# A change to a kernel

A Trainium2 kernel in raw Bass. Each change is traced through the code before it is run; then its result is given, and at the end why.

## The inputs

From the reference program:

~~~python
kernel_name = 'mk_xattn_seq_d2_seqx_r4_06a0a1'
~~~

The reference program's inputs, by name, type and shape:

~~~text
x: float32 [8, 100, 512]
ctx_2048: float32 [8, 361, 512]
mask_BxS2_bf1: bool [8, 361]
L0_xattn_ln1_scale: float32 [512]
L0_xattn_ln1_offset: float32 [512]
L0_xattn_wq1: float32 [512, 2048]
L0_xattn_bq1: float32 [2048]
L0_xattn_wk1: float32 [512, 2048]
L0_xattn_bk1: float32 [2048]
L0_xattn_wv1: float32 [512, 2048]
L0_xattn_bv1: float32 [2048]
L0_xattn_wo1: float32 [2048, 512]
L0_xattn_bo1: float32 [512]
L0_xattn_bias_k1: float32 [1, 1, 16, 128]
L0_xattn_bias_v1: float32 [1, 1, 16, 128]
L0_xattn_ln2_scale: float32 [512]
L0_xattn_ln2_offset: float32 [512]
L0_xattn_wq2: float32 [512, 2048]
L0_xattn_bq2: float32 [2048]
L0_xattn_wk2: float32 [512, 2048]
L0_xattn_bk2: float32 [2048]
L0_xattn_wv2: float32 [512, 2048]
L0_xattn_bv2: float32 [2048]
L0_xattn_wo2: float32 [2048, 512]
L0_xattn_bo2: float32 [512]
L0_xattn_bias_k2: float32 [1, 1, 16, 128]
L0_xattn_bias_v2: float32 [1, 1, 16, 128]
L0_xattn_ln_mlp_scale: float32 [512]
L0_xattn_ln_mlp_offset: float32 [512]
L0_xattn_w_fc1: float32 [512, 2048]
L0_xattn_b_fc1: float32 [2048]
L0_xattn_w_fc2: float32 [2048, 512]
L0_xattn_b_fc2: float32 [512]
L1_xattn_ln1_w: float32 [512]
L1_xattn_ln1_b: float32 [512]
L1_xattn_q_w: float32 [512, 512]
L1_xattn_q_b: float32 [512]
L1_xattn_k_w: float32 [512, 512]
L1_xattn_k_b: float32 [512]
L1_xattn_v_w: float32 [512, 512]
L1_xattn_v_b: float32 [512]
L1_xattn_cproj_w: float32 [512, 512]
L1_xattn_cproj_b: float32 [512]
L1_xattn_ln2_w: float32 [512]
L1_xattn_ln2_b: float32 [512]
L1_xattn_fc_w: float32 [512, 2048]
L1_xattn_fc_b: float32 [2048]
L1_xattn_proj_w: float32 [2048, 512]
L1_xattn_proj_b: float32 [512]
~~~

## The kernel

This version passes the check below. Parts that the changes do not touch are left out, as marked.

~~~python
import itertools
from contextlib import ExitStack
import concourse.bass as bass
from concourse import mybir
ALU = mybir.AluOpType
ACT = mybir.ActivationFunctionType
F32 = mybir.dt.float32
F32R = mybir.dt.float32r
U8 = mybir.dt.uint8
P = 128
BATCH, LQ, LK, D = 8, 100, 361, 512
NB = BATCH // 2
ROWS = NB * LQ
# ... lines 14 to 29 left out
NG = 12
# ... lines 31 to 34 left out
PB = 3
# ... lines 36 to 52 left out
def column_table():
    at, n = {}, 0
    for name, rows in COLUMNS:
        at[name] = n
        n += rows
    return at
def stage_of(G):
    return (G // 3) % 2, (G // 3) // 2
def heads(G):
    return GROUP_HEADS[G % 3] if 0 <= G < NG else 0
# ... lines 63 to 73 left out
TILES = [(G, b, j) for G in range(NG) for b in range(NB) for j in range(tiles_of(G))]
TILE = {tile: n for n, tile in enumerate(TILES)}
UNITS = [(G, b, c, k) for G in range(NG) for b in range(NB) for c in range(DC) for k in range(passes(G))]
UNIT = {unit: n for n, unit in enumerate(UNITS)}
NT, NU = len(TILES), len(UNITS)
NH = sum(heads(G) for G in range(NG))
def last_tile(G, b=NB - 1):
    return TILE[G, b, tiles_of(G) - 1] + 1
def last_unit(G, b=NB - 1, c=DC - 1):
    return UNIT[G, b, c, passes(G) - 1] + 1
def projections(G):
    now, before = heads(G), heads(G - 1)
    items = []
    extra = 0
    for h in range(now):
        items.append(("q", G, h))
        if h >= 2:
            items.append(("e", G, extra))
            extra += 1
    if before:
        items.append(("v", G - 1, 0))
    while extra < now:
        items.append(("e", G, extra))
        extra += 1
    for s in range(max(now, before)):
        if s + 1 < before:
# ... lines 100 to 107 stand in the diff
for items_ in PROJ:
    for kind_, G_, h_ in items_:
        if kind_ in "qv":
            PROJ_OUT.append((kind_, G_, h_, 0))
        elif kind_ == "k":
            PROJ_OUT += [(kind_, G_, h_, c_) for c_ in range(DC)]
PROJ_AT = {key: n for n, key in enumerate(PROJ_OUT)}
PROJ_HIGH = list(itertools.accumulate(key[0] != "v" for key in PROJ_OUT))
HEAD_AT = {("v", G, h): sum(heads(g) for g in range(G)) + h for G in range(NG) for h in range(heads(G))}
def proj_after(G):
    return sum(len([1 for key in PROJ_OUT if key[:2] in (("q", g), ("k", g), ("v", g - 1))]) for g in range(G + 1))
def sum_step(G, b, c, k):
    n = tiles_of(G)
    return n * (b + 1) + LAG + (c if n == 4 else [0, 0, 1, 1, 2, 2, 3, 4][2 * c + k])
def group_steps(G):
    return sum_step(G, NB - 1, DC - 1, passes(G) - 1) + 1
def sums_at(G, i):
    return [(b, c, k) for b in range(NB) for c in range(DC) for k in range(passes(G)) if sum_step(G, b, c, k) == i]
def natural_step(G, b, c):
    return sum_step(G, b - 1, c, passes(G) - 1) + 2
def naturals_at(G, i):
# ... lines 129 to 139 left out
def job_list():
    jobs = [(-1, n, item) for n, item in enumerate(item for items in PROJ for item in items if item[0] != "e")]
    def add(due, *key):
        jobs.append((due, len(jobs), key))
# ... lines 144 to 165 left out
FIRST_JOB = [sum(len([1 for item in items if item[0] != "e"]) for items in PROJ[:G]) for G in range(NG + 2)]
# ... lines 167 to 170 left out
    return key[0] in "ko" or key[0] == "b" and key[1] % NF > 0 or key[0] == "a" and key[1] % NF > 2
# ... lines 172 to 177 left out
def build(nc, T, out):
# ... lines 179 to 186 left out
    p_dram = nc.dram_tensor("p_rows", [NB * NG, BROWS], F32, kind="Internal").ap()
    e_dram = nc.dram_tensor("e_rows", [NG, 2, NB * BROWS], F32, kind="Internal").ap()
    q_dram = nc.dram_tensor("q_parts", [BATCH, P, 2, 4, LQ], F32, kind="Internal").ap()
    with ExitStack() as ctx:
        place = {"next": 16512}
        def sb(name, shape, dt, at=None, skip=0):
            size = 4 if dt != U8 else 1
            for s in shape[1:]:
                size *= s
            if at is None:
                where = place["next"]
                place["next"] += (size + 31) // 32 * 32
            else:
                where = at + skip
            place[name] = where
            assert where + size <= 229344, (name, where + size)
# ... lines 203 to 218 left out
        p0_col = sb("p0_col", [P, 20], F32)
# ... lines 220 to 225 left out
        nmax, denom, rden, eps = stat[:, 0:4], stat[:, 4:8], stat[:, 8:12], stat[:, 12:13]
# ... lines 227 to 232 left out
        HT = [hT0, hT1]
        ln_q = [sb("ln_q0", [P, DC, ROWS], F32, place["hT"]), sb("ln_q1", [P, DC, ROWS], F32, place["pT"], 19200)]
        ln_c = [sb("ln_c0", [P, DC, ROWS], F32, place["hT"], 4 * DC * ROWS),
                sb("ln_c1", [P, DC, ROWS], F32, place["pT"], 19200 + 4 * DC * ROWS)]
        part = [sb("part0", [P, MB, 2, ROWS], F32R, place["pT"]),
                sb("part1", [P, MB, 2, ROWS], F32R, place["QU"], 25600)]
        gtmp = [sb("gtmp0", [P, MB, ROWS], F32, place["pT"], 8 * MB * ROWS),
                sb("gtmp1", [P, MB, ROWS], F32, place["QU"])]
        w1 = sb("w1", [P, 4, 2, D], F32R, place["ctxN"] - 4096)
        w1_raw = sb("w1_raw", [P, 4, 2, D], F32, place["ctxN"] - 4096)
        mask_u8 = sb("mask_u8", [P, 2, 364], U8, place["p0_all"], 3200)
        q3 = sb("q3", [3 * HD1, 2, HG, 4 * LQ], F32R, place["QU"])
        k3 = sb("k3", [3 * HD1, 2, HG, LT], F32R, place["QU"], 12800)
        v1 = sb("v1", [P, 2, 2, TC * D], F32R, place["QU"], 25600)
        kw = sb("kw", [P, 4, 2, D], F32R, place["QU"], 50176)
        kw_raw = sb("kw_raw", [P, 4, 2, D], F32, place["QU"], 50176)
        kT = sb("kT", [P, 2, 2, LT], F32R, place["QU"], 66560)
        pT1 = sb("pT1", [P, 2, 2, TC * ROWS], F32R, place["pT"])
        prob1 = sb("prob1", [P, PB, PW], F32, place["prob"])
        mask_off = sb("mask_off", [P, 2, LT], F32, place["e_rows"])
# ... lines 253 to 259 stand in the diff
        ACC = [2, 3, 4, 7]
        UP_BANK = [[0, 1, 6], [0, 1, 5]]
        K1_BANK, X1_BANK, A1_BANK = 0, 1, 6
        T1_BANK = [4, 7]
        class S:
            pass
        def sem(name):
            return ctx.enter_context(nc.semaphore(name))
        S.cols_in = sem("cols_in")
        S.ident_cleared = sem("ident_cleared")
        S.ident_ready = sem("ident_ready")
        S.mean_ready = sem("mean_ready")
        S.prob_cleared = sem("prob_cleared")
        S.strip_cleared = sem("strip_cleared")
        S.extra_a = sem("extra_a")
        S.extra_ready = sem("extra_ready")
        S.eps_ready = sem("eps_ready")
        S.w_hi = sem("w_hi")
        S.wb_hi = sem("wb_hi")
        S.w_ready = sem("w_ready")
        S.proj_mm = sem("proj_mm")
        S.proj_hi = sem("proj_hi")
        S.proj_done = sem("proj_done")
        S.e_mm = sem("e_mm")
        S.e_copied = sem("e_copied")
        S.e_out = sem("e_out")
        S.e_in = sem("e_in")
        S.e_ready = sem("e_ready")
        S.e_put = sem("e_put")
        S.oc_mm = sem("oc_mm")
        S.s_mm = sem("s_mm")
        S.t_mm = sem("t_mm")
        S.u_mm = sem("u_mm")
        S.o_mm = sem("o_mm")
        S.nm_ready = sem("nm_ready")
        S.exp_ready = sem("exp_ready")
        S.rden_ready = sem("rden_ready")
        S.p_ready = sem("p_ready")
        S.pt_hi = sem("pt_hi")
        S.pt_lo = sem("pt_lo")
        S.p0_copied = sem("p0_copied")
        S.u_hi = sem("u_hi")
        S.u_lo = sem("u_lo")
        S.v_hi = sem("v_hi")
        S.v_lo = sem("v_lo")
        S.x_add = sem("x_add")
        S.ln_sum = sem("ln_sum")
        S.ln_mean = sem("ln_mean")
        S.ln_cent = sem("ln_cent")
        S.ln_sq = sem("ln_sq")
        S.ln_ss = sem("ln_ss")
        S.ln_var = sem("ln_var")
        S.ln_std = sem("ln_std")
        S.ln_rstd = sem("ln_rstd")
        S.ln_cs = sem("ln_cs")
        S.ln_y = sem("ln_y")
        S.ln_hi = sem("ln_hi")
        S.ln_lo = sem("ln_lo")
        S.up_mm = sem("up_mm")
        S.dn_mm = sem("dn_mm")
        S.m_mm = sem("m_mm")
        S.m_gelu = sem("m_gelu")
        S.m_hi = sem("m_hi")
        S.m_lo = sem("m_lo")
        S.m_add = sem("m_add")
        S.q1_mm = sem("q1_mm")
        S.q1_hi = sem("q1_hi")
        S.q1_lo = sem("q1_lo")
        S.mask_a = sem("mask_a")
        S.mask_ready = sem("mask_ready")
        S.k1_mm = sem("k1_mm")
        S.k1_hi = sem("k1_hi")
        S.k1_lo = sem("k1_lo")
        S.v1_mm = sem("v1_mm")
        S.v1_hi = sem("v1_hi")
        S.v1_lo = sem("v1_lo")
        S.s1_mm = sem("s1_mm")
        S.nm1_ready = sem("nm1_ready")
        S.exp1_ready = sem("exp1_ready")
        S.rden1_ready = sem("rden1_ready")
        S.p1_ready = sem("p1_ready")
        S.p1_act = sem("p1_act")
        S.t1_mm = sem("t1_mm")
        S.pt1_hi = sem("pt1_hi")
        S.pt1_lo = sem("pt1_lo")
        S.a_mm = sem("a_mm")
        S.y_hi = sem("y_hi")
        S.y_lo = sem("y_lo")
        S.at_in = sem("at_in")
        S.k1_out = [sem(f"k1_out{k}") for k in range(2)]
        S.k3_in = [sem(f"k3_in{k}") for k in range(2)]
        S.k1w_in = sem("k1w_in")
        S.k1w_hi = sem("k1w_hi")
        S.k1w_lo = sem("k1w_lo")
        S.v1w_in = sem("v1w_in")
        S.v1w_hi = sem("v1w_hi")
        S.v1w_lo = sem("v1w_lo")
        S.c_mm = sem("c_mm")
        S.c_add = sem("c_add")
        S.cT_hi = sem("cT_hi")
        S.cT_lo = sem("cT_lo")
        S.cN_hi = sem("cN_hi")
        S.cN_lo = sem("cN_lo")
        S.cN_last = sem("cN_last")
        S.x0_in = [sem(f"x0_in{k}") for k in range(2)]
        S.table_a = sem("table_a")
        S.x_in = [sem(f"x_in{k}") for k in range(2)]
        S.w_in = [sem(f"w_in{k}") for k in range(STAGE)]
        S.ctxT_in = [sem(f"ctxT_in{k}") for k in range(2)]
        S.ctx_saved = [sem(f"ctx_saved{k}") for k in range(2)]
        S.ctxN_in = [sem(f"ctxN_in{k}") for k in range(DC)]
        S.p0_out = [sem(f"p0_out{b}") for b in range(NB)]
        S.p0_in = [sem(f"p0_in{b}") for b in range(NB)]
        S.mask_in = [sem(f"mask_in{k}") for k in range(2)]
        S.qs_out = [sem(f"qs_out{k}") for k in range(2)]
        S.qm_in = [sem(f"qm_in{k}") for k in range(2)]
        S.out_saved = [sem(f"out_saved{k}") for k in range(2)]
# ... lines 377 to 386 left out
        def released(key):
            kind = key[0]
            if kind in "qv":
                return S.proj_mm, PROJ_AT[kind, key[1], key[2], 0] + 1
            if kind == "k":
                return S.proj_mm, PROJ_AT[kind, key[1], key[2], DC - 1] + 1
# ... lines 393 to 401 left out
        def source_of(key):
            kind = key[0]
            if kind in "qkvo":
                return T["w" + kind][stage_of(key[1])[1], first_head(key[1]) + key[2]]
            if kind in "ab":
                return T["f" + kind][key[1] // NF, key[1] % FF]
            return T[kind][key[-1]]
        def hT_c(hT, p_, c):
            return hT[:, p_, c * ROWS:(c + 1) * ROWS]
        def x_c(half, c):
            return xT[:, half, c * ROWS:(c + 1) * ROWS]
        def by_batch(t):
            return t.rearrange("p (b n) -> p b n", b=NB)
        def qu_head(p_, c, h):
            return by_batch(QU[:, p_, c])[:, :, h * LQ:(h + 1) * LQ]
        def q_head(p_, h):
            return by_batch(qT[:, p_])[:, :, h * LQ:(h + 1) * LQ]
        def tile_columns(G, b, j):
            return b * BROWS + j * tile_rows(G), b * BROWS + (j + 1) * tile_rows(G)
        def extra_strip(G, h):
            layer, n = stage_of(G)[1], 2 * MAXH
# ... lines 423 to 429 stand in the diff
            return bank[T_BANK[n % 2]][:, 0:TC * tile_rows(TILES[n][0])].rearrange("p (t n) -> p t n", t=TC)
        def sum_bank(G, b, c, k):
            first, last = pass_columns(G, k)
            return bank[U_BANK[UNIT[G, b, c, k] % 2]][:, 0:last - first]
        def sum_part(G, b, c, k, p_):
            first, last = pass_columns(G, k)
            return QU[:, p_, c, b * BROWS + first:b * BROWS + last]
        def v_slot(G, h):
            return HEAD_AT["v", G, h] % 2
        def p_rows(t, h):
            return t.rearrange("p (t n) -> p t n", t=TC)[:, :, h * LQ:(h + 1) * LQ]
        def turned(bank_):
            return bank_[:, 0:TC * LQ].rearrange("p (t n) -> p t n", t=TC)
        def head_col(name, G, h):
            layer = stage_of(G)[1]
            k = col[f"L0_xattn_{name}{layer + 1}"] + first_head(G) + h
            return cols[:, k:k + 1]
        def col_c(name, c):
            return cols[:, col[name] + c:col[name] + c + 1]
        def ctxT_c(i, c, t0=0, t1=LT):
            return [ctxT[:, i % 2, p_, c * LT + t0:c * LT + t1] for p_ in range(2)]
# ... lines 451 to 488 left out
        def ln_bank(li):
            if 1 <= li <= 4:
                return bank[N_BANK][:, 0:ROWS]
            return bank[{7: X1_BANK, 8: X1_BANK, 9: CPROJ_BANK[1]}.get(li, M_BANK)][:, 0:ROWS]
        def q1_bank(Q):
            return bank[[6, 5, 1, 6][Q] if Q < 4 else X1_BANK][:, 0:ROWS]
        def up_bank(f):
            return bank[UP_BANK[f // NF][f % NF % MB]][:, 0:ROWS]
# ... lines 497 to 500 left out
        def v1_bank(b, t):
            return bank[[5, 6, 1][t] if b == 0 else 5]
# ... lines 503 to 509 left out
        def _(sp):
# ... lines 511 to 517 left out
            def save_ctxT(i):
                sp.wait_ge(S.cT_lo, 2 * SAVED.index(i) + 2)
                for p_ in range(2):
                    sp.dma_start(c_dram[batch_of(i), :, p_], f32(ctxT[:, i % 2, p_, :])).then_inc(S.ctx_saved[i % 2], 16)
            def load_ctxT(i):
                if i >= 2:
                    before = i - 2
                    if before < NB * NG:
                        sp.wait_ge(S.s_mm, last_tile(before // NB, before % NB))
                        if before in SAVED:
                            sp.wait_ge(S.ctx_saved[before % 2], 32 * (SAVED.index(before) // 2 + 1))
                    else:
                        sp.wait_ge(S.k1_mm, 4 * (before - NB * NG) + 4)
                        sp.wait_ge(S.v1_mm, TC * (before - NB * NG) + TC)
                if loaded_raw(i):
                    sp.dma_start(ctxT_raw[:, i % 2, 1, :], T["ctx"][batch_of(i), :, NAT:NAT + TRA])\
                        .then_inc(S.ctxT_in[i % 2], 16)
                    return
                batch = batch_of(i) if i < NB * NG else i - NB * NG
                sp.wait_ge(S.ctx_saved[batch % 2], 32 * (batch // 2 + 1))
                for p_ in range(2):
                    sp.dma_start(f32(ctxT[:, i % 2, p_, :]), c_dram[batch, :, p_]).then_inc(S.ctxT_in[i % 2], 16)
            def load_ctxN(G, b, c):
                if b:
                    sp.wait_ge(S.u_mm, last_unit(G, b - 1, c))
                elif G:
# ... lines 544 to 546 left out
            def save_p0(G, b):
                size, n = tile_rows(G), tiles_of(G)
                sp.wait_ge(S.p0_copied, last_tile(G, b))
                sp.dma_start(p_dram[NB * G + b, 0:size * n].rearrange("(j r) -> r j", r=size),
                             p0_col[0:size, b * n:(b + 1) * n], allow_slow_non_contiguous=True).then_inc(S.p0_out[b], 16)
            def spread_p0(G, b):
                sp.wait_ge(S.p0_out[b], 16 * (G + 1))
                if G >= 1:
                    sp.wait_ge(S.proj_done, PROJ_AT["v", G - 1, heads(G - 1) - 1, 0] + 1)
                width = heads(G) * LQ
                sp.dma_start(p0_all[:, b, 0:width], p_dram[NB * G + b:NB * G + b + 1, 0:width]
                             .broadcast_to([P, width])).then_inc(S.p0_in[b], 16)
            def save_e(G):
                n = heads(G)
                sp.wait_ge(S.e_copied, G + 1)
# ... lines 562 to 565 left out
            def load_e(G):
                size = tile_rows(G)
# ... lines 568 to 570 left out
                for k in range(2):
                    sp.dma_start(e_part[0:size, k, 0:NB * tiles_of(G)],
                                 e_dram[G, k, 0:heads(G) * ROWS].rearrange("(t r) -> r t", r=size),
# ... lines 574 to 614 left out
            def load_values_weight():
                sp.wait_ge(S.proj_done, len(PROJ_OUT))
# ... lines 617 to 623 left out
                    sp.dma_start(kw_raw[:, j, 1, :], T["1k"][j]).then_inc(S.k1w_in, 16)
            def load_mask(b):
                if b < 2:
                    sp.wait_ge(S.proj_done, len(PROJ_OUT))
                else:
                    sp.wait_ge(S.mask_ready, b - 1)
                sp.dma_start(mask_u8[0:LQ, b % 2, 0:LK], T["mask"][b:b + 1, :].broadcast_to([LQ, LK]))\
                    .then_inc(S.mask_in[b % 2], 16)
            def save_out(half, c):
                sp.wait_ge(S.m_add, DC * (2 + half) + c + 1)
                sp.dma_start(out[half, :, c * ROWS:(c + 1) * ROWS], x_c(half, c)).then_inc(S.out_saved[half], 16)
            for k in range(2):
                a = slice(2 * k * ROWS, (2 * k + 2) * ROWS)
                sp.dma_start(xT[:, 0, a], T["x"][0, :, a]).then_inc(S.x0_in[k], 16)
            load_jobs(1)
            sp.dma_start(cols[:], T["cols"]).then_inc(S.cols_in, 16)
            load_jobs(STAGE)
            load_ctxT(0)
            load_jobs(STAGE + 2)
            load_ctxT(1)
            load_jobs(STAGE + MS)
# ... lines 645 to 652 stand in the diff
                        load_e(G)
                    if G == 0 and j == 5:
                        sp.dma_start(xT[:, 1], T["x"][1]).then_inc(S.x_in[1], 16)
                if G == NG:
                    break
                n = tiles_of(G)
                for i in range(group_steps(G)):
                    if G in RAW_GROUPS and i in (0, 1):
                        save_ctxT(NB * G + i)
# ... lines 662 to 677 stand in the diff
                load_jobs(jobs_due(T_MLP[0] + F - 1) + STAGE)
                if F in (4, 5):
                    load_mask(F - 4)
                if F == 5:
                    load_values_weight()
                if F == 7:
                    load_keys_weight()
            save_q(0)
            save_k(1)
            load_k(0)
            save_q(1)
            load_jobs(jobs_due(T_MLP[0] + NF) + STAGE)
            save_q(2)
            save_q(3)
            load_q(0)
            load_q(1)
            for s in range(NS + BEHIND):
                if s - 1 - S_Q1 in range(4):
                    save_q(4 + s - 1 - S_Q1)
                if s + 1 < NS:
                    load_k(s + 1)
# ... lines 699 to 709 left out
                if s % 4 == 1 and s // 4 + 2 < BATCH:
                    load_ctxT(NB * NG + s // 4 + 2)
# ... lines 712 to 721 left out
        def _(pool):
# ... lines 723 to 726 left out
            def place_free(key):
# ... lines 728 to 730 left out
                elif kind == "1c" and key[1] == 1:
                    pool.wait_ge(S.v1_mm, BATCH * TC)
                elif M_AT[key] >= MS:
                    pool.wait_ge(*released(IN_M[M_AT[key] - MS]))
            def split(j):
# ... lines 736 to 741 left out
                else:
                    place_free(key)
                    nc.gpsimd.tensor_scalar(hi, src, 1.0, 1.0, ALU.mult, ALU.mult).then_inc(S.w_hi, 1)
                    pool.wait_ge(S.w_hi, POOL_HIGH[j])
                nc.gpsimd.tensor_tensor(lo, src, f32(hi), ALU.subtract).then_inc(S.w_ready, 1)
            def convert_mask(b):
                if b < 2:
                    pool.wait_ge(S.proj_done, len(PROJ_OUT))
# ... lines 750 to 753 left out
                nc.gpsimd.tensor_scalar(mask, mask_u8[0:LQ, b % 2, 0:LK], 1.0, 1.0, ALU.mult, ALU.mult)\
                    .then_inc(S.mask_a, 1)
                pool.wait_ge(S.mask_a, b + 1)
                nc.gpsimd.tensor_scalar(mask, mask, -1.0, FMAX, ALU.add, ALU.mult).then_inc(S.mask_ready, 1)
# ... lines 758 to 776 left out
            def norm_scale(li):
                k = norm_buffer(li)
                pool.wait_ge(S.ln_rstd, 2 * li + 2)
                for c in range(DC):
                    y = ln_c[k][:, c, :]
                    pool.wait_ge(S.ln_cs, DC * BY_POOL.index(li) + c + 1)
                    nc.gpsimd.tensor_tensor(y, y, lnb[:, 1, :], ALU.mult).then_inc(S.ln_y, 1)
# ... lines 784 to 789 left out
            for G in range(NG + 1):
                for j in range(FIRST_JOB[G], FIRST_JOB[G + 1]):
                    split(j + MS)
                if G == NG:
# ... lines 794 to 796 left out
                for i in range(group_steps(G)):
# ... lines 798 to 813 left out
            for j in range(FIRST_JOB[NG + 1] + MS, len(JOBS)):
# ... lines 815 to 819 left out
        def _(pe):
            def split_mms(dst, parts_l, parts_r, first, last):
                order = [(0, 0), (0, 1), (1, 0)]
                for k, (a, b) in enumerate(order):
                    mm = pe.matmul(dst, parts_l[a], parts_r[b], start=first and k == 0,
# ... lines 825 to 828 left out
            def norm_ready(li):
                pe.wait_ge(S.ln_hi, DC * li + DC)
                pe.wait_ge(S.ln_lo, DC * li + DC)
            def first_mean():
                for c in range(DC):
                    pe.wait_ge(S.x0_in[c // 2], 16)
                    mm = pe.matmul(bank[M_BANK][:, 0:ROWS], mean_w[:], x_c(0, c), start=c == 0, stop=c == DC - 1)
                mm.then_inc(S.ln_mean, 1)
            def first_var():
                for c in range(DC):
                    pe.wait_ge(S.ln_sq, c + 1)
                    mm = pe.matmul(bank[T_BANK[0]][:, 0:ROWS], mean_w[:], ln_q[0][:, c, :], start=c == 0, stop=c == DC - 1)
                mm.then_inc(S.ln_var, 1)
            def norm_mean(li):
                pe.wait_ge(S.ln_sum, 3 * li)
                pe.matmul(ln_bank(li), mean_w[:], lnb[:, 0, :], start=True, stop=True)\
                    .then_inc(S.ln_mean, 1)
            def norm_var(li):
                pe.wait_ge(S.ln_ss, 3 * li)
                pe.wait_ge(S.ln_cent, DC * li + DC)
                pe.matmul(ln_bank(li), mean_w[:], lnb[:, 1, :], start=True, stop=True)\
# ... lines 850 to 857 stand in the diff
                if h == 0 and G:
                    pe.wait_ge(S.nm_ready, last_tile(G - 1))
                    if G % 3 == 0:
                        norm_ready(G // 3)
                        pe.wait_ge(S.ln_std, G // 3 + 1)
                proj_bank_free(("q", G, h, 0))
                for c in range(DC):
                    if G == 0 and h == 0:
                        pe.wait_ge(S.ln_hi, c + 1)
                        pe.wait_ge(S.ln_lo, c + 1)
                    mm = split_mms(proj_bank(("q", G, h, 0)), w_cols(key, c), [hT_c(hT0, 0, c), hT_c(hT0, 1, c)],
                                   c == 0, c == DC - 1)
                mm.then_inc(S.proj_mm, 1)
            def fold(G, h):
                key = ("k", G, h)
                tile_ready(key)
                pe.wait_ge(S.proj_done, PROJ_AT["q", G, h, 0] + 1)
                for c in range(DC):
                    proj_bank_free(("k", G, h, c))
                    split_mms(proj_bank(("k", G, h, c)), w_cols(key, c), [q_head(p_, h) for p_ in range(2)],
                              True, True).then_inc(S.proj_mm, 1)
# ... lines 879 to 884 stand in the diff
                                   start=h == 0 and p_ == 0, stop=h == heads(G) - 1 and p_ == 1)
                if h == heads(G) - 1:
                    mm.then_inc(S.e_mm, 1)
            def logits(n):
                G, b, j = TILES[n]
                i = NB * G + b
                if j == 0:
                    if loaded_raw(i):
                        pe.wait_ge(S.cT_lo, 2 * SAVED.index(i) + 2)
                    else:
                        pe.wait_ge(*context_in(i))
                if b == 0:
# ... lines 897 to 903 stand in the diff
                                   ctxT_c(i, c), c == 0, c == DC - 1)
                mm.then_inc(S.s_mm, 1)
            def turn(n):
                G, b, j = TILES[n]
                size = tile_rows(G)
                pe.wait_ge(S.p_ready, n + 1)
                if n >= 2:
                    pe.wait_ge(S.pt_lo, n - 1)
                if G and b == 0 and j < 2:
                    pe.wait_ge(S.x_add, DC * (G - 1) + 1 + j)
                for t in range(TC):
                    mm = pe.transpose(bank[T_BANK[n % 2]][:, t * size:(t + 1) * size],
                                      prob[0:size, n % PB, t * P:(t + 1) * P], ident[0:size, 0:size])
                mm.then_inc(S.t_mm, 1)
            def value_sums(G, b, c, k):
                un = UNIT[G, b, c, k]
                first, last = pass_columns(G, k)
                if c == 0 and k == 0:
                    pe.wait_ge(S.pt_lo, last_tile(G, b))
                if k == 0:
                    if b < NB - 1:
# ... lines 925 to 930 left out
                    pe.wait_ge(S.x_add, DC * G)
                for t in range(TC):
                    K = TK[t]
                    mm = split_mms(sum_bank(G, b, c, k), [ctxN[0:K, c, p_, t * P:(t + 1) * P] for p_ in range(2)],
                                   [pT[0:K, b % 2, p_, t * BROWS + first:t * BROWS + last] for p_ in range(2)],
                                   t == 0, t == TC - 1)
                mm.then_inc(S.u_mm, 1)
            def values(G, h):
                key = ("v", G, h)
                tile_ready(key)
                if h == 0:
                    pe.wait_ge(S.u_lo, last_unit(G))
                proj_bank_free(("v", G, h, 0))
                for c in range(DC):
                    mm = split_mms(proj_bank(("v", G, h, 0)), w_cols(key, c), [qu_head(p_, c, h) for p_ in range(2)],
                                   c == 0, c == DC - 1)
                mm.then_inc(S.proj_mm, 1)
            def project(G, h):
                key = ("o", G, h)
                tile_ready(key)
                last = h == heads(G) - 1
# ... lines 952 to 957 stand in the diff
                    if last and c < DC - 1:
                        mm.then_inc(S.oc_mm, 1)
                mm.then_inc(S.o_mm, 1)
            def up(f):
                key = ("a", f)
                tile_ready(key)
                if f < 2:
                    pe.wait_ge(S.proj_done, len(PROJ_OUT))
                elif f == NF:
                    pe.wait_ge(S.k1_lo, NS)
                elif f == NF + 1:
                    pe.wait_ge(S.ln_std, 9)
                elif f == 2:
                    pe.wait_ge(S.x_add, DC * NG - 1)
                elif f == NF + 2:
                    pe.wait_ge(S.v1_lo, BATCH * TC)
                else:
                    pe.wait_ge(S.m_gelu, f - MB + 1)
                li = {0: 4, FF: 5, 2 * FF: 8, 3 * FF: 9}
                if f in li:
# ... lines 978 to 983 left out
            def down(f):
# ... lines 985 to 988 left out
                if f == 0:
                    pe.wait_ge(S.proj_done, len(PROJ_OUT))
                    pe.wait_ge(S.x_add, DC * NG)
                elif f == NF:
                    pe.wait_ge(S.nm1_ready, NU1)
                    pe.wait_ge(S.pt1_lo, NU1)
                elif f % FF == 0:
                    pe.wait_ge(S.m_add, DC * (f // FF))
                for c in range(DC):
                    mm = split_mms(bank[ACC[c]][:, 0:ROWS], w_cols(key, c), gelu_parts(f),
# ... lines 999 to 1015 left out
            def values1(b, t, chunks):
                i = NB * NG + b
                if chunks[0] == 0:
# ... lines 1019 to 1022 left out
                    elif b == 0:
# ... lines 1024 to 1032 left out
            def keys1(s, chunks):
                b, j = divmod(s, 4)
                i = NB * NG + b
# ... lines 1036 to 1045 left out
                for c in chunks:
                    w = [kw[:, j, p_, c * P:(c + 1) * P] for p_ in range(2)]
                    mm = split_mms(bank[K1_BANK][:, 0:LT], w, ctxT_c(i, c), c == 0, c == DC - 1)
                if c == DC - 1:
                    mm.then_inc(S.k1_mm, 1)
            def logits1(u):
# ... lines 1052 to 1061 left out
                pe.matmul(bank[2 + u % 2][0:LQ, 0:LT], q3[:, b % 2, i, j * LQ:(j + 1) * LQ], k3[:, s % 2, i, :],
                          start=True, stop=True).then_inc(S.s1_mm, 1)
            def turn1(u):
# ... lines 1065 to 1070 left out
                for t in range(TC):
                    mm = pe.transpose(bank[T1_BANK[u % 2]][:, t * LQ:(t + 1) * LQ], prob1[0:LQ, u % PB, t * P:(t + 1) * P],
                                      ident[0:LQ, 0:LQ])
                mm.then_inc(S.t1_mm, 1)
            def value_sums1(s, t):
# ... lines 1076 to 1084 left out
                mm = split_mms(bank[A1_BANK][:, 0:ROWS],
# ... lines 1086 to 1090 left out
            def project1(half, c):
# ... lines 1092 to 1101 left out
                for j in range(4):
                    mm = split_mms(bank[CPROJ_BANK[half]][:, 0:ROWS], w_cols(("1c", half, j), c),
# ... lines 1104 to 1109 left out
            for G in range(NG + 1):
                for kind, g, h in PROJ[G]:
                    if G == NG and (kind, h) == ("o", MAXH - 1):
# ... lines 1113 to 1115 left out
                    elif kind == "k":
                        fold(g, h)
                    elif kind == "e":
                        extra_logits(g, h)
                    elif kind == "v":
# ... lines 1121 to 1123 left out
                if G == NG:
# ... lines 1125 to 1127 left out
                for i in range(group_steps(G)):
                    if i < n:
                        logits(TILE[G, 0, 0] + i)
                    if LAG <= i < n + LAG:
                        turn(TILE[G, 0, 0] + i - LAG)
# ... lines 1133 to 1138 left out
            def mlp_steps(m):
                for F in range(NF):
                    if F + 2 < NF:
                        up(NF * m + F + 2)
                    elif m == 0 and F == NF - 2:
                        keys1(0, range(DC))
                    elif m == 0:
# ... lines 1146 to 1192 left out
        def _(act):
# ... lines 1194 to 1206 left out
            def norm_std(li):
                act.wait_ge(S.ln_var, li + 1)
                nc.scalar.activation(lnb[:, 0, :], ln_bank(li) if li else bank[T_BANK[0]][:, 0:ROWS], ACT.Sqrt, bias=eps)\
# ... lines 1210 to 1215 left out
            def query_high(G, h):
                act.wait_ge(S.proj_mm, PROJ_AT["q", G, h, 0] + 1)
                high(q_head(0, h), by_batch(proj_bank(("q", G, h, 0))), head_col("bq", G, h)).then_inc(S.proj_hi, 1)
            def fold_high(G, h, c):
                act.wait_ge(S.proj_mm, PROJ_AT["k", G, h, c] + 1)
# ... lines 1221 to 1225 left out
            def extra_copy(G):
# ... lines 1227 to 1229 left out
                high(e_rows[0:2 * MAXH, :], bank[E_BANK][0:2 * MAXH, 0:ROWS]).then_inc(S.e_copied, 1)
            def exponent(n):
                act.wait_ge(S.nm_ready, n + 1)
                size = tile_rows(TILES[n][0])
                x, k = prob[0:size, n % PB, 0:LT], n % PB
                nc.scalar.activation(x, x, ACT.Exp, scale=-1.0, bias=nmax[0:size, k:k + 1],
                                     accum_out=denom[0:size, k:k + 1]).then_inc(S.exp_ready, 1)
# ... lines 1237 to 1239 left out
            def value_high(G, h):
                act.wait_ge(S.proj_done, PROJ_AT["v", G, h, 0] + 1)
# ... lines 1242 to 1245 left out
            def gelu_high(f):
# ... lines 1247 to 1250 left out
                elif f == NF:
# ... lines 1252 to 1279 left out
            def key1_high(s):
# ... lines 1281 to 1283 left out
                high(kT[:, s % 2, 0, :], bank[K1_BANK][:, 0:LT], col_c("L1_xattn_k_b", s % 4)).then_inc(S.k1_hi, 1)
            def turned1_high(u):
                s, i = divmod(u, HG)
                act.wait_ge(S.t1_mm, u + 1)
                high(p_rows(pT1[:, s % 2, 0, :], i), turned(bank[T1_BANK[u % 2]])).then_inc(S.pt1_hi, 1)
# ... lines 1289 to 1293 left out
            def normalise1(u):
                act.wait_ge(S.rden1_ready, u + 1)
                x, k = prob1[0:LQ, u % PB, 0:LK], u % PB
                nc.scalar.activation(x, x, ACT.Identity, scale=rden[0:LQ, k:k + 1]).then_inc(S.p1_act, 1)
            def value_sum1_high(s):
# ... lines 1299 to 1303 left out
                high(heads_out[:, 0, :], bank[A1_BANK][:, 0:ROWS], col_c("L1_xattn_v_b", s % 4)).then_inc(S.y_hi, 1)
# ... lines 1305 to 1328 left out
            for G in range(NG + 1):
                j = FIRST_JOB[G]
                for kind, g, h in PROJ[G]:
                    if G == NG and (kind, h) == ("o", MAXH - 1):
# ... lines 1333 to 1335 left out
                    elif kind == "k":
                        for c in range(DC):
                            fold_high(g, h, c)
                    elif kind == "v":
# ... lines 1340 to 1346 left out
                    k = j - FIRST_JOB[G]
                    if G < NG and k in (5, 6, 7, 8):
# ... lines 1349 to 1352 left out
                if G == NG:
# ... lines 1354 to 1356 left out
                for i in range(group_steps(G)):
                    if LAG <= i < n + LAG:
                        turned_high(TILE[G, 0, 0] + i - LAG)
                    if i < n:
                        exponent(TILE[G, 0, 0] + i)
# ... lines 1362 to 1375 left out
            def mlp_steps(m):
                for F in range(NF):
# ... lines 1378 to 1381 left out
                    elif m == 0 and F == NF - 2:
                        tile_high(("b", NF * m + F + 1))
                        key1_high(0)
                    elif m == 0:
# ... lines 1386 to 1450 left out
        def _(dve):
# ... lines 1452 to 1493 left out
            def norm_scale(li, chunks=range(DC)):
                k = norm_buffer(li)
                dve.wait_ge(S.ln_rstd, 2 * li + 2)
                for c in chunks:
                    y = ln_c[k][:, c, :]
                    nc.vector.scalar_tensor_tensor(out=y, in0=y, scalar=col_c(norm_cols(li)[0], c),
                                                   in1=lnb[:, 1, :], op0=ALU.mult, op1=ALU.mult).then_inc(S.ln_y, 1)
            def norm_low(li, chunks=range(DC)):
                k = norm_buffer(li)
                for c in chunks:
                    dve.wait_ge(S.ln_hi, DC * li + c + 1)
                    low(hT_c(HT[k], 1, c), ln_c[k][:, c, :], col_c(norm_cols(li)[1], c), hT_c(HT[k], 0, c))\
                        .then_inc(S.ln_lo, 1)
            def query_low(G, h):
                key = ("q", G, h, 0)
                dve.wait_ge(S.proj_hi, PROJ_HIGH[PROJ_AT[key]])
                low(q_head(1, h), by_batch(proj_bank(key)), head_col("bq", G, h), q_head(0, h)).then_inc(S.proj_done, 1)
            def fold_low(G, h, c):
                key = ("k", G, h, c)
                dve.wait_ge(S.proj_hi, PROJ_HIGH[PROJ_AT[key]])
                rest(qu_head(1, c, h), by_batch(proj_bank(key)), qu_head(0, c, h)).then_inc(S.proj_done, 1)
            def extra_add(G):
                n, size = NB * tiles_of(G), tile_rows(G)
                dve.wait_ge(S.e_in, 32 * (G + 1))
                nc.vector.tensor_tensor(e_col[0:size, 0:n], e_part[0:size, 0, 0:n], e_part[0:size, 1, 0:n], ALU.add)\
                    .then_inc(S.e_ready, 1)
            def put_extra(n):
# ... lines 1521 to 1527 stand in the diff
                nc.vector.tensor_copy(bank[2 + n % 2][0:size, 1:2], e_col[0:size, at:at + 1]).then_inc(S.e_put, 1)
            def maximum(n):
                k, size = n % PB, tile_rows(TILES[n][0])
                dve.wait_ge(S.s_mm, n + 1)
                dve.wait_ge(S.e_put, n + 1)
                if n >= PB:
                    dve.wait_ge(S.t_mm, n - PB + 1)
                nc.vector.tensor_scalar(prob[0:size, k, 0:LT], bank[2 + n % 2][0:size, 1:LT + 1], -SCALE0, None,
                                        ALU.mult, ALU.min, accum_out=nmax[0:size, k:k + 1]).then_inc(S.nm_ready, 1)
            def normalise(n):
                G, b, j = TILES[n]
                k, size = n % PB, tile_rows(G)
                dve.wait_ge(S.exp_ready, n + 1)
                nc.vector.reciprocal(rden[0:size, k:k + 1], denom[0:size, k:k + 1]).then_inc(S.rden_ready, 1)
# ... lines 1542 to 1554 stand in the diff
                rest(turned_to(G, b, j, 1), turned_from(n), turned_to(G, b, j, 0)).then_inc(S.pt_lo, 1)
            def value_sum_low(G, b, c, k):
                dve.wait_ge(S.u_hi, UNIT[G, b, c, k] + 1)
                rest(sum_part(G, b, c, k, 1), sum_bank(G, b, c, k), sum_part(G, b, c, k, 0)).then_inc(S.u_lo, 1)
            def value_add(G, h):
                layer, at = stage_of(G)[1], HEAD_AT["v", G, h]
                dve.wait_ge(S.proj_mm, PROJ_AT["v", G, h, 0] + 1)
                if h == 0:
                    for b in range(NB):
                        dve.wait_ge(S.p0_in[b], 16 * (G + 1))
                if at >= 2:
                    dve.wait_ge(S.v_lo, at - 1)
                k = first_head(G) + h
                nc.vector.scalar_tensor_tensor(
                    out=by_batch(tmp[:, v_slot(G, h), :]), in0=p0_all[:, :, h * LQ:(h + 1) * LQ],
                    scalar=extra_v[:, layer, k:k + 1], in1=by_batch(proj_bank(("v", G, h, 0))),
                    op0=ALU.mult, op1=ALU.add).then_inc(S.proj_done, 1)
            def value_low(G, h):
                k = v_slot(G, h)
                dve.wait_ge(S.v_hi, HEAD_AT["v", G, h] + 1)
                low(v_parts[:, k, 1, :], tmp[:, k, :], head_col("bv", G, h), v_parts[:, k, 0, :]).then_inc(S.v_lo, 1)
            def projected(G, c):
# ... lines 1577 to 1581 left out
                add_to_x(half, c, bank[O_BANK[c]][:, 0:ROWS], f"L0_xattn_bo{layer + 1}" if G % 3 == 0 else None)\
# ... lines 1583 to 1587 left out
            def mlp_add(f):
                m, half = divmod(f // FF, 2)
                for c in range(DC):
# ... lines 1591 to 1594 left out
                    add_to_x(half, c, bank[ACC[c]][:, 0:ROWS], mlp[m][1]).then_inc(S.m_add, 1)
# ... lines 1596 to 1604 left out
            def key1_low(s):
                dve.wait_ge(S.k1_hi, s + 1)
                low(kT[:, s % 2, 1, :], bank[K1_BANK][:, 0:LT], col_c("L1_xattn_k_b", s % 4), kT[:, s % 2, 0, :])\
                    .then_inc(S.k1_lo, 1)
            def maximum1(u):
# ... lines 1610 to 1615 left out
                nc.vector.tensor_tensor_reduce(out=prob1[0:LQ, k, 0:LK], in0=bank[2 + u % 2][0:LQ, 0:LK],
# ... lines 1617 to 1619 left out
            def inverse1(u):
                k = u % PB
                dve.wait_ge(S.exp1_ready, u + 1)
                nc.vector.reciprocal(rden[0:LQ, k:k + 1], denom[0:LQ, k:k + 1]).then_inc(S.rden1_ready, 1)
            def normalise1(u):
# ... lines 1625 to 1627 left out
                nc.vector.tensor_scalar(x, x, rden[0:LQ, k:k + 1], None, ALU.mult).then_inc(S.p1_ready, 1)
            def turned1_low(u):
                s, i = divmod(u, HG)
                dve.wait_ge(S.pt1_hi, u + 1)
                rest(p_rows(pT1[:, s % 2, 1, :], i), turned(bank[T1_BANK[u % 2]]), p_rows(pT1[:, s % 2, 0, :], i))\
                    .then_inc(S.pt1_lo, 1)
            def value_sum1_low(s):
                dve.wait_ge(S.y_hi, s + 1)
                low(heads_out[:, 1, :], bank[A1_BANK][:, 0:ROWS], col_c("L1_xattn_v_b", s % 4), heads_out[:, 0, :])\
# ... lines 1637 to 1643 left out
            def projected1(half, c):
                dve.wait_ge(S.c_mm, DC * half + c + 1)
                add_to_x(half, c, bank[CPROJ_BANK[half]][:, 0:ROWS], "L1_xattn_cproj_b").then_inc(S.c_add, 1)
            def context_low(i):
                for k in range(2):
                    a = slice(k * HALF_T, (k + 1) * HALF_T)
                    dve.wait_ge(S.cT_hi, 2 * SAVED.index(i) + k + 1)
# ... lines 1651 to 1671 left out
                dve.wait_ge(S.extra_a, 2 + 2 * layer)
                nc.vector.tensor_tensor(lower, raw, f32(high), ALU.subtract).then_inc(S.extra_ready, 1)
                nc.vector.tensor_tensor(extra_v[:, layer, :], cols[:, bias_v:bias_v + HEADS],
                                        cols[:, bv:bv + HEADS], ALU.subtract).then_inc(S.extra_ready, 1)
            norm_rstd(0)
            dve.wait_ge(S.extra_ready, 4)
            dve.wait_ge(S.prob_cleared, 1)
            norm_scale(0)
            norm_low(0)
            for G in range(NG + 1):
                k = 0
                late = None
                for kind, g, h in PROJ[G]:
                    if G == NG and (kind, h) == ("o", MAXH - 1):
                        gelu_low(0)
                    if kind == "q":
                        query_low(g, h)
                    elif kind == "k":
                        for c in range(DC):
                            fold_low(g, h, c)
                    elif kind == "v":
# ... lines 1693 to 1700 stand in the diff
                        context_low(NB * G + k - 3)
                    k += kind != "e"
                if G == NG:
# ... lines 1704 to 1715 stand in the diff
                        turned_low(first + i - LAG)
                    if i < n:
                        normalise(first + i)
                    if G in RAW_GROUPS and i in (7, 11):
                        context_low(NB * G + i // 4 + 1)
                    for b, c, k in sums_at(G, i):
                        value_sum_low(G, b, c, k)
                    for b, c in naturals_at(G, i):
                        if b == NB - 1:
                            natural_low(G, b, c)
                    if G in LN_GROUP and i in (7, 8):
                        norm_centre(LN_GROUP[G], (2 * (i - 7), 2 * (i - 7) + 1))
                    if G in LN_GROUP and i in (14, 15):
                        norm_rstd(LN_GROUP[G], (i - 14,))
                    if G in LN_GROUP and i in (19, 20):
                        norm_low(LN_GROUP[G], (2 * (i - 19), 2 * (i - 19) + 1))
            def mlp_steps(m):
                for F in range(NF):
                    if F + 2 < NF:
                        gelu_low(NF * m + F + 2)
                    elif m == 0 and F == NF - 2:
                        key1_low(0)
                    elif m == 0:
# ... lines 1739 to 1816 left out
def kernel(**inputs):
# ... lines 1818 to 1826 left out
    a = {k: _np.asarray(v) for k, v in inputs.items()}
# ... lines 1828 to 1849 left out
    for name, value in host.items():
# ... lines 1851 to 1859 left out
~~~

## The check

Each version is built for the chip and then run in the instruction-level simulator with its race detector on. The run must end, and the outputs must be finite and agree with the reference within bounds. A version can fail by a data race, a semaphore race, a deadlock, NaN or inf, wrong values, a read of memory that it has not written, or a refusal by the build. The simulator fills memory that was never written with NaN and refuses most reads of bytes that still belong to an earlier tile. The race detector takes semaphore waits and drains, with what follows from them, as order. Queue order serves between TensorE's matmuls and transposes, except in the row-tile case below; on another engine it does not order a compute instruction's write after an earlier compute instruction's read, whatever the distance. It also counts as data races, when nothing orders them, two engines on one PSUM bank and 32-partition quadrant, reads included; two matmuls from different row tiles of one tiling mode into one bank and quadrant; and two Pool instructions in which different Q7 cores both read or both write the same 16 partitions, the cores being counted from each operand's start partition. A wait on an engine's compute instruction covers its earlier compute instructions. Most reads of SBUF or PSUM bytes last written under another tensor's name are refused, padding included.

## Change 1, to the kernel above

~~~diff
--- before.py
+++ after.py
@@ -100,8 +100,10 @@
             items.append(("v", G - 1, s + 1))
         if s < now:
             items.append(("k", G, s))
-        if s < before:
+        if s < before and (s < before - 1 or now <= before):
             items.append(("o", G - 1, s))
+    if now > before > 0:
+        items.append(("o", G - 1, before - 1))
     return items
 PROJ = [projections(G) for G in range(NG + 1)]
 PROJ_OUT = []
@@ -253,7 +255,7 @@
         qs = [sb("qs0", [P, 2, ROWS], F32R, place["lnb"]), sb("qs1", [P, 2, ROWS], F32R, place["QU"], 72352)]
         attnT, heads_out = [hT1, hT0], qs[1]
         bank = [ctx.enter_context(nc.psum_tensor(f"bank{i}", [P, 512], F32)) for i in range(8)]
-        M_BANK, N_BANK, E_BANK = 5, 0, 3
+        M_BANK, N_BANK, E_BANK = 5, 0, 4
         T_BANK = [4, 5]
         U_BANK = [6, 7]
         O_BANK = [4, 5, 6, 7]
@@ -423,7 +425,7 @@
             at = n * (layer * HEADS + first_head(G) + h) + MAXH - 1 - h
             return strip[:, at:at + n]
         def proj_bank(key):
-            return bank[PROJ_AT[key] % 3][:, 0:ROWS]
+            return bank[PROJ_AT[key] % 4][:, 0:ROWS]
         def turned_to(G, b, j, p_):
             return pT[:, b % 2, p_].rearrange("p (t n) -> p t n", t=TC)[:, :, j * tile_rows(G):(j + 1) * tile_rows(G)]
         def turned_from(n):
@@ -645,8 +647,12 @@
             for c in range(DC):
                 load_ctxN(0, 0, c)
             for G in range(NG + 1):
+                if G == NG:
+                    spread_p0(G - 1, NB - 1)
                 for j in range(FIRST_JOB[G], FIRST_JOB[G + 1]):
                     load_jobs(j + 1 + MS + STAGE)
+                    if 0 < G < NG and j - FIRST_JOB[G] == 2:
+                        spread_p0(G - 1, NB - 1)
                     if G < NG and j - FIRST_JOB[G] == heads(G) + 1:
                         save_e(G)
                     if G < NG and j - FIRST_JOB[G] == heads(G) + 3:
@@ -662,16 +668,18 @@
                     if G in RAW_GROUPS and i in (2 * n, 3 * n):
                         save_ctxT(NB * G + i // n)
                     if i < NB * n and i % n == n - 1:
-                        load_ctxT(NB * G + i // n + 2)
-                    if i < NB * n and i % n == n - 1:
+                        if i // n < NB - 1:
+                            load_ctxT(NB * G + i // n + 2)
                         save_p0(G, i // n)
-                    if i >= 2 and i - 2 < NB * n and (i - 2) % n == n - 1:
-                        spread_p0(G, (i - 2) // n)
+                        if i // n > 0:
+                            spread_p0(G, i // n - 1)
                     for b, c, k in sums_at(G, i):
                         if k == passes(G) - 1 and b < NB - 1:
                             load_ctxN(G, b + 1, c)
                         elif k == passes(G) - 1 and G < NG - 1:
                             load_ctxN(G + 1, 0, c)
+                    if i == group_steps(G) - 4:
+                        load_ctxT(NB * G + NB + 1)
             for F in range(NF):
                 if F == NF - 1:
                     save_k(0)
@@ -850,8 +858,8 @@
                     .then_inc(S.ln_var, 1)
             def proj_bank_free(key):
                 n = PROJ_AT[key]
-                if n >= 3:
-                    pe.wait_ge(S.proj_done, n - 2)
+                if n >= 4:
+                    pe.wait_ge(S.proj_done, n - 3)
             def queries(G, h):
                 key = ("q", G, h)
                 tile_ready(key)
@@ -879,6 +887,8 @@
             def extra_logits(G, h):
                 pe.wait_ge(S.extra_ready, 4)
                 pe.wait_ge(S.proj_done, PROJ_AT["q", G, h, 0] + 1)
+                if h == 0 and G:
+                    pe.wait_ge(S.pt_lo, last_tile(G - 1))
                 for p_ in range(2):
                     mm = pe.matmul(bank[E_BANK][0:2 * MAXH, 0:ROWS].rearrange("p (b n) -> p b n", b=NB),
                                    extra_strip(G, h), q_head(p_, h),
@@ -897,7 +907,8 @@
                     pe.wait_ge(S.proj_done, PROJ_AT["k", G, j + 1, DC - 1] + 1)
                     if j == 0:
                         pe.wait_ge(S.proj_done, proj_after(G))
-                pe.wait_ge(S.e_put, n + 1)
+                if n >= 2:
+                    pe.wait_ge(S.e_put, n + 1)
                 first, last = tile_columns(G, b, j)
                 for c in range(DC):
                     mm = split_mms(bank[2 + n % 2][0:tile_rows(G), 2:LT + 2], [QU[:, p_, c, first:last] for p_ in range(2)],
@@ -952,6 +963,8 @@
                 pe.wait_ge(S.v_lo, HEAD_AT["v", G, h] + 1)
                 if h == 0:
                     pe.wait_ge(S.pt_lo, last_tile(G))
+                    if G < NG - 1:
+                        pe.wait_ge(S.e_copied, G + 2)
                 for c in range(DC):
                     mm = split_mms(bank[O_BANK[c]][:, 0:ROWS], w_cols(key, c), two(v_parts[:, v_slot(G, h)]),
                                    h == 0, last)
@@ -1521,7 +1534,9 @@
                 G = TILES[n][0]
                 size, at = tile_rows(G), n - TILE[G, 0, 0]
                 dve.wait_ge(S.e_ready, G + 1)
-                if at < 2:
+                if n < 2:
+                    dve.wait_ge(S.s_mm, n + 1)
+                elif at < 2:
                     dve.wait_ge(S.proj_mm, proj_after(G))
                 else:
                     dve.wait_ge(S.nm_ready, n - 1)
@@ -1542,13 +1557,12 @@
                 dve.wait_ge(S.rden_ready, n + 1)
                 x = prob[0:size, k, 0:LT]
                 at = n - TILE[G, 0, 0]
+                nc.vector.tensor_scalar(x, x, rden[0:size, k:k + 1], None, ALU.mult).then_inc(S.p_ready, 1)
                 if b == 0 and j == 0 and G:
                     for k_ in range(NB):
                         dve.wait_ge(S.p0_out[k_], 16 * G)
-                nc.vector.tensor_scalar(p0_col[0:size, at:at + 1], x[:, 0:1], rden[0:size, k:k + 1], None, ALU.mult)\
-                    .then_inc(S.p0_copied, 1)
-                dve.wait_ge(S.p0_copied, n + 1)
-                nc.vector.tensor_scalar(x, x, rden[0:size, k:k + 1], None, ALU.mult).then_inc(S.p_ready, 1)
+                dve.wait_ge(S.p_ready, n + 1)
+                nc.vector.tensor_copy(p0_col[0:size, at:at + 1], x[:, 0:1]).then_inc(S.p0_copied, 1)
             def turned_low(n):
                 G, b, j = TILES[n]
                 dve.wait_ge(S.pt_hi, n + 1)
@@ -1693,8 +1707,17 @@
                         value_add(g, h)
                     if late is not None:
                         value_low(*late)
-                    late = (g, h) if kind == "v" else None
+                        late = None
+                    if kind == "v":
+                        if PROJ[G][PROJ[G].index((kind, g, h)) + 1][0] == "k":
+                            late = (g, h)
+                        else:
+                            value_low(g, h)
                     if (kind, h) == ("o", heads(G - 1) - 1):
+                        if G < NG:
+                            extra_add(G)
+                            put_extra(TILE[G, 0, 0])
+                            put_extra(TILE[G, 0, 0] + 1)
                         for c in range(DC):
                             projected(g, c)
                     if G in RAW_GROUPS and k in (3, 4) and kind != "e":
@@ -1704,12 +1727,14 @@
                     gelu_low(1)
                     break
                 first, n = TILE[G, 0, 0], NB * tiles_of(G)
-                extra_add(G)
-                put_extra(first)
-                put_extra(first + 1)
+                if G == 0:
+                    extra_add(G)
+                    put_extra(first)
                 for i in range(group_steps(G)):
                     if i < n:
                         maximum(first + i)
+                    if G == 0 and i == 0:
+                        put_extra(first + 1)
                     if i + 2 < n:
                         put_extra(first + i + 2)
                     if LAG <= i < n + LAG:
~~~

### Trace

1. Hunks in order.
- `projections`: when `now > before > 0`, the last "o" moves behind the last "k".
- `E_BANK` 3→4; `proj_bank` modulo 3→4 (banks 0..3).
- SP: the last `spread_p0` of a group moves into the next group; one `load_ctxT` per group moves to `group_steps(G) - 4`.
- `proj_bank_free`: `n >= 4`, count `n - 3`.
- `extra_logits` gains a `pt_lo` wait; `logits` drops `e_put` for n = 0, 1.
- `project` gains `e_copied, G + 2`; `put_extra` waits `s_mm` for n < 2.
- `normalise` scales first, then copies column 0 to `p0_col`.
- DVE: `value_low` is sometimes immediate; `extra_add` and two `put_extra` move before `projected`; group 0 keeps its own form.

2. Shapes. `GROUP_HEADS` is left out. "o" `MAXH - 1` closes the last group, and `sum_step` has a 4-tile and a two-pass form. This reads as 5, 5, 6 heads with 4, 4, 5 tiles per batch. The first tile of every group is then even: 0, 16, 32, 52.

3. Item order for now = 6, before = 5: q0 q1 q2 e0 q3 e1 q4 e2 q5 e3 v0 e4 e5, v1 k0 o0, ..., v4 k3 o3, k4, k5, o4. Is "o4" lost or doubled? The loop skips it at s = 4 and the tail appends it once. For before = 6, now = 5, o5 is emitted at s = 5. For G = 12, `now` is 0 and the old rule holds. Jobs are built from `PROJ`, so weights follow the same order. `PROJ_OUT` holds no "o", so its counts stay.

4. Bank rotation. Output n uses bank n % 4, last used by n - 4. `proj_done >= n - 3` means outputs 0..n-4 are finished, since DVE increments in list order. The ACT read of that bank is covered, because `fold_low` and `query_low` wait on `proj_hi`. Output 4 waits for 1, which is output 0 done.

5. Bank 3 is now both a projection and a logits bank. Can q0 of group G overwrite logits still being read? `pe.wait_ge(S.nm_ready, last_tile(G - 1))` covers the `maximum` reads of banks 2 and 3. At G = 12 there is no q; v0 waits `u_lo, last_unit(G)`, a DVE increment issued after every `maximum`. In the other direction, `logits` at j = 0 waits `proj_done, proj_after(G)`. `down(0)` writes bank 3 after `proj_done, len(PROJ_OUT)`. Both directions hold.

6. Norm bank 0 against the shifted rotation. `norm_rstd` runs in DVE steps 14 and 15, and `maximum` of step 15 follows the first of these. Its `ln_std` wait lies in left-out lines. G % 3 == 0 adds an explicit `ln_std` wait. Bank 0 was already in the rotation. Nothing printed opens this.

7. Bank 4 for the extra logits. Earlier users are turned tiles (even n) and `O_BANK[0]`. `pt_lo, last_tile(G - 1)` covers DVE reads, and ACT reads through `pt_hi`. The older o result was released before the turn of the same group by `x_add, DC * (G - 1) + 1 + j`. Between e0 and the last e, PE issues only q and v0, into banks 0..3, so the open accumulation group keeps its bits. In group 0, `first_var` used bank 4; q0 waits for `ln_hi`, far behind ACT's read.

8. Who guards bank 4 after the extras? `project(G, 0)` runs in `PROJ[G + 1]` and waits `e_copied, G + 2`, exactly the count of group G + 1. For G = 11 there is no such group, and the test `G < NG - 1` skips it. In group 0, `turn(0)` follows `p_ready`, exp, `nm_ready`, `e_put`, `e_ready`, `e_in`, and `save_e`'s wait on `e_copied`. That chain closes it.

9. Can `e_copied` wait behind o0? The last "e" precedes v1, k0, o0 on PE. The ACT call site of `extra_copy` is left out. The function needs the extras' matmuls, already issued. SP asks for `e_copied` at job heads + 1, which is v1. No cycle is visible.

10. DVE `put_extra` for G > 0. It runs at the last "o", after every fold of the group. `proj_mm, proj_after(G)` is reached by PE before that "o". `extra_add`'s increment, waited as `e_ready`, covers earlier DVE reads of banks 2 and 3. ACT's reads came before `fold_low`. PE is then only in banks 4..7. `logits(first)` waits `e_put`. `e_col` is rewritten after the last group's `put_extra`, which `rden_ready` waits cover.

11. `extra_add` now precedes `projected`: could `e_in` need `x_add`? SP issues `load_e` at job heads + 3 = 8, with loads tied to conversions and releases near job 8, well before the last "o". Lines 568-570 are left out; printed waits show no cycle.

12. Group 0. PE: `logits(0)` needs no `e_put`. DVE: `put_extra(0)` waits `s_mm` 1, then `maximum(0)`. `put_extra(1)` waits `s_mm` 2, and PE reaches `logits(1)` without DVE. `put_extra(2)` waits `nm_ready` 1, and `logits(2)` waits `e_put` 3. The matmul writes columns 2 onward and DVE writes column 1. The Trainium skill's PSUM page says `first_mm` clears bits, not data, and DVE writes do not touch the bits, so either order gives the same bytes. Engines alternate on each bank under a semaphore.

13. `normalise`. The copy waits `p_ready, n + 1` before reading x, so it reads scaled data; column 0 times `rden` is the old value. PE reads the same slot, read against read. The next write of slot n % 3 is `maximum(n + 3)` on the same queue. `normalise(n + 1)` and `(n + 2)` wait `rden_ready` in between, covering the copy. `save_p0` waits `p0_copied`. The `p0_out` waits still stand before the first `p0_col` write.

14. Spread schedule. At i = 2n-1, 3n-1, 4n-1 batches 0, 1, 2 go out; batch 3 goes at job 2 of the next group, or before the loop at G = 12. `value_add` needs all four at v0. Reaching SP job 2 needs releases around q2, which do not depend on v0. `p0_all` overwrite waits on the previous group's last `proj_done`. Four spreads per group match `16 * (G + 1)`.

15. `load_ctxT`. Batches 0, 1, 2 load +2, +3, +4; the deferred call loads `NB * G + 5`. With 16 tiles it is SP step 16 + LAG, after step 15. Slot order is kept, and logits need it only at batch 1 of the next group. The last, 49, is still loaded. SP waits there on `u_mm` of sums PE reaches without this context.

16. `value_low`. v0 is followed by an "e" (or v1 at G = 12), so it is immediate. It waits `v_hi`, and `value_high` needs `proj_done`, already incremented. At G = 12, v2's slot needs o0, issued before v2, which needs `v_lo` of v0. With a "k" next, it runs after that fold, before PE's o needs it. No item is skipped, because `late` is cleared only after use.

17. Weighing. No printed line yields a race, a cycle or a changed value. The riskiest new access is the extra-logits group in bank 4 beside turned tiles and o sums; `pt_lo, last_tile(G - 1)` and `e_copied, G + 2` close it. The residual risk is the unseen ACT position of `extra_copy` and the waits of `load_e`, which could make a hang. The forecast is a pass.

Verdict before the run: it passes the check (chance of passing: 83 in 100).

### Result

The version passed the check. It also gave the right result on a Trainium2 chip.

## Why change 1 passed

A near version failed with a data race:

~~~text
RaceCondition: Single-core race (core 0)
READ(bank3) without proper synchronization with prior op WRITE(bank3) which is DVE instruction #63, but this READ is only synchronized with DVE instructions through #61.
Prior Instruction I-24420 : DVE TensorCopy wait:S[s_mm]>=2 out=[dt.float32@bank3_set+1:[[512, 125], [1, 1]]] in=[dt.float32@e_col_63_set+1:[[20, 125], [1, 1]]]  update:S[e_put]++1
[cut]
~~~

From that version to this one:

~~~diff
--- before.py
+++ after.py
@@ -101,6 +101,8 @@
         if s < now:
             items.append(("k", G, s))
-        if s < before:
+        if s < before and (s < before - 1 or now <= before):
             items.append(("o", G - 1, s))
+    if now > before > 0:
+        items.append(("o", G - 1, before - 1))
     return items
 PROJ = [projections(G) for G in range(NG + 1)]
@@ -646,7 +648,9 @@
                 load_ctxN(0, 0, c)
             for G in range(NG + 1):
+                if G == NG:
+                    spread_p0(G - 1, NB - 1)
                 for j in range(FIRST_JOB[G], FIRST_JOB[G + 1]):
                     load_jobs(j + 1 + MS + STAGE)
-                    if G and j - FIRST_JOB[G] == 2:
+                    if 0 < G < NG and j - FIRST_JOB[G] == 2:
                         spread_p0(G - 1, NB - 1)
                     if G < NG and j - FIRST_JOB[G] == heads(G) + 1:
@@ -1728,8 +1732,8 @@
                     put_extra(first)
                 for i in range(group_steps(G)):
-                    if G == 0 and i == 1:
-                        put_extra(first + 1)
                     if i < n:
                         maximum(first + i)
+                    if G == 0 and i == 0:
+                        put_extra(first + 1)
                     if i + 2 < n:
                         put_extra(first + i + 2)
~~~

The easiest place to break is group 0, where `put_extra(first + 1)` became a special case. `maximum(n)` reads column 1 of its bank, which a DVE copy wrote, under `dve.wait_ge(S.e_put, n + 1)`. That count holds only if the copies are issued in tile order.

Here the DVE order is put 0, `maximum(0)`, put 1, put 2, `maximum(1)`. `e_put` reaches 2 with put 1, so `maximum(1)`'s wait covers its own column.

The near version placed the put before `maximum` at `i == 1`, giving put 0, `maximum(0)`, put 2, put 1, `maximum(1)`. There `e_put` is already 2 after put 2, so the wait does not cover put 1. The message shows this: the unsynchronized prior write is the `s_mm>=2` copy into `bank3`, DVE #63, with order only through #61. It does not name the reader; likely it is `maximum(1)`.

The deciding rule comes from the message, and the Vector engine page agrees: queue order does not make a same-engine read after write safe. The count comes from the code.

The extra logits in bank 4 are kept by `pe.wait_ge(S.pt_lo, last_tile(G - 1))` and `pe.wait_ge(S.e_copied, G + 2)`.

The trace in hindsight. The forecast was right. Step 12 came nearest: it checked `s_mm` and `nm_ready`, but "Engines alternate on each bank under a semaphore" never counted `e_put` for `maximum(1)`, the wait the near version broke. Steps 7, 8 and 13 close real risks.
Step 9, "which is v1", fails for group 0, which has no "v" items: job heads + 1 is k1 there. Step 11, "job heads + 3 = 8", fits five heads only; on step 3's own six heads it is 9. Neither changes the finding.
Steps 2 and 3 guess the head counts; steps 6, 9 and 11 rest on left-out lines. The pass settles the doubts about `extra_copy`'s position and `load_e`'s waits.

To carry over. When a change moves one of several DVE writes that share a counting semaphore, list the increments in issue order and check that each waiter's count includes its own write, same-engine readers included.
